# A change to a kernel

A Trainium2 kernel in Tile for eight cores. Each change is traced through the code before it is run; then its result is given, and at the end why.

## The inputs

From the reference program:

~~~python
kernel_name = 'mk_adaln_d1_jaxref_r8_2b9be3'
~~~

The reference program's inputs, by name, type and shape, before any split over the cores:

~~~text
L0_attn_x: bfloat16 [8, 512, 128]
L0_attn_Wq: bfloat16 [128, 128]
L0_attn_bq: bfloat16 [128]
L0_attn_Wk: bfloat16 [128, 128]
L0_attn_bk: bfloat16 [128]
L0_attn_Wv: bfloat16 [128, 128]
L0_attn_bv: bfloat16 [128]
L0_attn_Wp: bfloat16 [128, 128]
L0_attn_bp: bfloat16 [128]
L0_ffn_shared_gate: bfloat16 [256, 128]
L0_ffn_shared_up: bfloat16 [256, 128]
L0_ffn_shared_down: bfloat16 [128, 256]
L0_ffn_gate_w: bfloat16 [8, 128, 256]
L0_ffn_up_w: bfloat16 [8, 128, 256]
L0_ffn_down_w: bfloat16 [8, 256, 128]
L0_ffn_router_w: bfloat16 [8, 128]
L0_ffn_routing_bias: bfloat16 [8]
L0_c: bfloat16 [8, 128]
L0_wmod: bfloat16 [128, 768]
~~~

## The kernel

This version passes the check below.

~~~python
import numpy as np
import ml_dtypes
import concourse.bass as bass
import concourse.tile as tile
from concourse import mybir
from concourse.kernels.custom_comms.mesh import tile_mesh_allgather_device
BF = mybir.dt.bfloat16
FH = mybir.dt.float16
F32 = mybir.dt.float32
ALU = mybir.AluOpType
ACTF = mybir.ActivationFunctionType
ET = mybir.EngineType
AX = mybir.AxisListType
NH = 16
DH = 8
NE = 8
EPS = 1e-5
CHUNKS = ((0, 1), (2, 3))
def input_shard_spec():
    b = ("core_a", "core_b", "hbm")
    return {"L0_attn_x": (b, None, None), "L0_c": (b, None)}
def _consts():
    ident = np.eye(128, dtype=np.float32)
    hm = (np.arange(128)[:, None] // DH == np.arange(NH)[None, :]).astype(np.float32)
    iota = np.broadcast_to(np.arange(NE, dtype=np.float32)[None, :], (128, NE))
    b = np.concatenate([ident, hm, iota], axis=1).astype(ml_dtypes.bfloat16)
    return np.concatenate([ident.astype(np.float16).view(np.uint16), b.view(np.uint16)], axis=1).view(ml_dtypes.bfloat16)
def kernel(tc, ins, outs):
    nc = tc.nc
    out = outs[0]
    V, A, T, G = nc.vector, nc.scalar, nc.tensor, nc.gpsimd
    cst = nc.inline_tensor(_consts(), name="cst")
    with (
        tc.sbuf_pool(name="w", bufs=1) as wp,
        tc.sbuf_pool(name="s", bufs=2) as sp,
        tc.sbuf_pool(name="pt", bufs=3) as pp,
        tc.psum_pool(name="ps", bufs=3) as ps,
        tc.psum_pool(name="ps1", bufs=1) as ps1,
    ):
        x = wp.tile([128, 4, 128], BF, name="x")
        w4 = wp.tile([128, 4, 128], BF, name="w4")
        ct = wp.tile([128, 1], BF, name="ct")
        cs = wp.tile([128, 280], BF, name="cs")
        wmod = wp.tile([128, 768], BF, name="wmod")
        b4 = wp.tile([128, 4], BF, name="b4")
        rw = wp.tile([8, 128], BF, name="rw")
        rbb = wp.tile([128, 8], BF, name="rbb")
        gw = wp.tile([128, 9, 256], BF, name="gw")
        uw = wp.tile([128, 9, 256], BF, name="uw")
        dw = wp.tile([128, 9, 2, 128], BF, name="dw")
        sg = wp.tile([128, 2, 128], BF, name="sg")
        su = wp.tile([128, 2, 128], BF, name="su")
        sd = wp.tile([128, 256], BF, name="sd")
        S = nc.sync
        S.dma_start(out=x[:], in_=ins["L0_attn_x"][0].rearrange("(p j) c -> p j c", j=4))
        A.dma_start(out=ct[:], in_=ins["L0_c"].rearrange("a k -> k a"))
        G.dma_start(out=cs[:], in_=cst[:, :])
        A.dma_start(out=wmod[:], in_=ins["L0_wmod"][:, :])
        S.dma_start(out=w4[:, 0], in_=ins["L0_attn_Wq"][:, :])
        G.dma_start(out=w4[:, 1], in_=ins["L0_attn_Wk"][:, :])
        S.dma_start(out=w4[:, 2], in_=ins["L0_attn_Wv"][:, :])
        G.dma_start(out=w4[:, 3], in_=ins["L0_attn_Wp"][:, :])
        for i, n in enumerate(("bq", "bk", "bv", "bp")):
            S.dma_start(out=b4[:, i : i + 1], in_=ins["L0_attn_" + n][:].unsqueeze(1))
        identh = cs[:, 0:128].bitcast(FH)
        ident = cs[:, 128:256]
        hm = cs[:, 256:272]
        iota = cs[:, 272:280]
        mhalf = wp.tile([128, 4], F32, name="mhalf")
        G.memset(mhalf[:], -0.5)
        eb = wp.tile([128, 4], F32, name="eb")
        G.memset(eb[:], float(np.e))
        onesh = wp.tile([128, 128], FH, name="onesh")
        vaug = wp.tile([128, 4, NH, 9], FH, name="vaug")
        def ln_stats(src, nj, nm):
            st = wp.tile([128, nj, 6], F32, name="st" + nm)
            mv = wp.tile([128, nj, 2], F32, name="mv" + nm)
            for j in range(nj):
                V.bn_stats(st[:, j], src[:, j])
                V.bn_aggr(mv[:, j], st[:, j])
            rs = wp.tile([128, nj], F32, name="rs" + nm)
            V.tensor_scalar(rs[:], mv[:, :, 1], EPS, None, ALU.add)
            G.tensor_tensor(rs[:], rs[:], mhalf[:, 0:nj], ALU.pow)
            return mv, rs
        def ln_T(src, nj, mvrs, sc1, sh, nm, tp):
            mv, rs = mvrs
            xn = wp.tile([128, nj, 128], FH, name="xn" + nm)
            for j in range(nj):
                V.tensor_scalar(xn[:, j], src[:, j], mv[:, j, 0:1], rs[:, j : j + 1], ALU.subtract, ALU.mult)
            for j in range(nj):
                T.transpose(tp[:, j * 128 : (j + 1) * 128], xn[:, j], identh)
            hT = wp.tile([128, nj * 128], FH, name="hT" + nm)
            V.tensor_scalar(hT[:], tp[:, 0 : nj * 128], sc1, sh, ALU.mult, ALU.add)
            return hT
        e1 = wp.tile([128, 1], F32, name="e1")
        A.activation(e1[:], ct[:], ACTF.Exp, scale=-1.0)
        ln1 = ln_stats(x, 4, "1")
        V.tensor_scalar(e1[:], e1[:], 1.0, None, ALU.add)
        V.reciprocal(e1[:], e1[:])
        V.tensor_tensor(e1[:], ct[:], e1[:], ALU.mult)
        cT = wp.tile([128, 2], BF, name="cT")
        V.tensor_copy(cT[:, 0:1], e1[:])
        V.tensor_tensor(cT[:, 1:2], e1[:], cT[:, 0:1], ALU.subtract)
        mps = ps.tile([128, 2, 512], F32, name="mps", tag="S")
        for i in range(6):
            T.matmul(mps[:, 0, 2 * i : 2 * i + 2], wmod[:, i * 128 : (i + 1) * 128], cT[:], start=True, stop=True)
        mod = wp.tile([128, 6], F32, name="mod")
        V.tensor_reduce(mod[:], mps[:, 0, 0:12].rearrange("p (i z) -> p i z", z=2), AX.X, ALU.add)
        V.tensor_scalar(mod[:, 1::3], mod[:, 1::3], 1.0, None, ALU.add)
        sw = wp.tile([128, 4, 128], FH, name="sw")
        A.activation(sw[:, 0:2], w4[:, 0:2], ACTF.Sign)
        A.activation(sw[:, 2:4], w4[:, 2:4], ACTF.Sign)
        al = wp.tile([128, 4], F32, name="al")
        V.tensor_reduce(al[:, 0:2], w4[:, 0:2], AX.X, ALU.add, apply_absolute_value=True)
        V.tensor_scalar(al[:, 0:2], al[:, 0:2], 1.0 / 128, None, ALU.mult)
        bb = wp.tile([128, 4], F32, name="bb")
        V.tensor_copy(bb[:], b4[:])
        wT = wp.tile([128, 4, 128], FH, name="wT")
        wtp = ps.tile([128, 4, 512], FH, name="wtp", tag="S")
        for i in range(3):
            T.transpose(wtp[:, 0, i * 128 : (i + 1) * 128], sw[:, i], identh)
        A.copy(wT[:, 0:3].rearrange("p a b -> p (a b)"), wtp[:, 0, 0:384])
        tp1 = ps.tile([128, 2, 1024], FH, name="tp1", tag="S")
        hT = ln_T(x, 4, ln1, mod[:, 1:2], mod[:, 0:1], "1", tp1[:, 0])
        qk = ps.tile([128, 2, 512], F32, name="qk", tag="S")
        T.matmul(qk[:, 0], wT[:, 0], hT[:], start=True, stop=True)
        T.matmul(qk[:, 1], wT[:, 1], hT[:], start=True, stop=True)
        q = wp.tile([128, 512], FH, name="q")
        k = wp.tile([128, 512], FH, name="k")
        V.tensor_scalar(q[:], qk[:, 0], al[:, 0:1], bb[:, 0:1], ALU.mult, ALU.add)
        A.activation(k[:], qk[:, 1], ACTF.Identity, scale=al[:, 1:2], bias=bb[:, 1:2])
        vps = ps.tile([128, 2, 512], F32, name="vps", tag="S")
        for s in range(4):
            T.matmul(vps[:, 0, s * 128 : (s + 1) * 128], hT[:, s * 128 : (s + 1) * 128], wT[:, 2], start=True, stop=True)
        G.memset(vaug[:], 1.0)
        V.tensor_copy(vaug[:, :, :, 0:8], vps[:, 0].rearrange("p (s h d) -> p s h d", s=4, h=NH))
        qm = [wp.tile([128, NH, len(ch) * 128], FH, name="qm%d" % c) for c, ch in enumerate(CHUNKS)]
        scale = DH ** -0.5
        def mask_head(c, h):
            ch = CHUNKS[c]
            eng = V if (c == 0 and h < 2) or h % 2 == 0 else G
            eng.tensor_scalar(
                qm[c][:, h], q[:, ch[0] * 128 : (ch[-1] + 1) * 128], hm[:, h : h + 1], None, ALU.mult
            )
        def late_loads():
            S.dma_start(out=sg[:], in_=ins["L0_ffn_shared_gate"].rearrange("(p i) h -> p i h", i=2))
            S.dma_start(out=su[:], in_=ins["L0_ffn_shared_up"].rearrange("(p i) h -> p i h", i=2))
            S.dma_start(out=sd[:], in_=ins["L0_ffn_shared_down"][:, :])
            S.dma_start(out=rw[:], in_=ins["L0_ffn_router_w"][:, :])
            S.dma_start(out=rbb[:], in_=ins["L0_ffn_routing_bias"][:].partition_broadcast(128))
            S.dma_start(out=gw[:, 0:8], in_=ins["L0_ffn_gate_w"].rearrange("e h i -> h e i"))
            S.dma_start(out=uw[:, 0:8], in_=ins["L0_ffn_up_w"].rearrange("e h i -> h e i"))
            S.dma_start(out=dw[:, 0:8], in_=ins["L0_ffn_down_w"].rearrange("e (p i) h -> p e i h", i=2))
        late_loads()
        G.memset(onesh[:], 1.0)
        rwT = wp.tile([128, 8], BF, name="rwT")
        gbB = wp.tile([128, 128], F32, name="gbB")
        gabp = wp.tile([128, 2], F32, name="gabp")
        dga = wp.tile([128, 128], FH, name="dga")
        dgb = wp.tile([128, 128], FH, name="dgb")
        def late_prep():
            gg = mod[:, 2::3]
            s2 = wp.tile([128, 2], F32, name="s2")
            V.tensor_scalar(s2[:], gg, 0.0, 2.0, ALU.is_ge, ALU.mult)
            V.scalar_tensor_tensor(gg, gg, -1.0, gg, ALU.mult, ALU.max)
            V.tensor_scalar(gg, gg, 0.25, None, ALU.max)
            V.scalar_tensor_tensor(gg, s2[:], -1.0, gg, ALU.add, ALU.mult)
            V.tensor_reduce(al[:, 2:4], w4[:, 2:4], AX.X, ALU.add, apply_absolute_value=True)
            V.tensor_scalar(al[:, 2:4], al[:, 2:4], 1.0 / 128, None, ALU.mult)
            apg = wp.tile([128, 1], F32, name="apg")
            V.tensor_tensor(apg[:], al[:, 3:4], mod[:, 2:3], ALU.mult)
            V.tensor_scalar(sw[:, 3], sw[:, 3], apg[:], None, ALU.mult)
            V.tensor_tensor(gabp[:, 0:1], mod[:, 2:3], bb[:, 3:4], ALU.mult)
            V.tensor_scalar(gabp[:, 1:2], mod[:, 5:6], 0.5, None, ALU.mult)
            V.tensor_scalar(dga[:], identh, gabp[:, 0:1], None, ALU.mult)
            V.tensor_scalar(dgb[:], identh, gabp[:, 1:2], None, ALU.mult)
            t1 = ps1.tile([128, 1024], FH, name="t1", tag="m")
            T.transpose(t1[:, 0:128], sw[:, 3], identh)
            V.tensor_copy(wT[:, 3], t1[:, 0:128])
            t2 = ps1.tile([128, 512], F32, name="t2", tag="m")
            T.matmul(t2[:, 0:128], onesh[:], dgb[:], start=True, stop=True)
            V.tensor_copy(gbB[:], t2[:, 0:128])
            t3 = ps1.tile([128, 1024], BF, name="t3", tag="m")
            for i in range(2):
                T.transpose(t3[:, i * 128 : (i + 1) * 128], sg[:, i], ident)
                T.transpose(t3[:, 256 + i * 128 : 256 + (i + 1) * 128], su[:, i], ident)
                T.transpose(t3[:, 512 + i * 128 : 512 + (i + 1) * 128], sd[:, i::2], ident)
            T.transpose(t3[:, 768:776], rw[:], ident[0:8, 0:8])
            V.tensor_copy(gw[:, 8], t3[:, 0:256])
            V.tensor_copy(uw[:, 8], t3[:, 256:512])
            V.tensor_copy(dw[:, 8].rearrange("p i h -> p (i h)"), t3[:, 512:768])
            V.tensor_copy(rwT[:], t3[:, 768:776])
        def scale_down():
            for e in (8, 0, 1, 2, 3, 4, 5, 6, 7):
                G.tensor_tensor(dw[:, e], dw[:, e], gbB[:].unsqueeze(1).to_broadcast([128, 2, 128]), ALU.mult)
        def attention(c):
            nj = len(CHUNKS[c])
            hp = 4 // nj
            yps = ps1.tile([128, 512], F32, name="yps%d" % c, tag="y")
            y4 = yps[:, 0 : nj * 144].rearrange("p (j h e) -> p j h e", j=nj, h=NH)
            first = True
            for hg in range(NH // hp):
                for i in range(hp):
                    mask_head(c, hg * hp + i)
                for s2 in range(2):
                    Sp = ps.tile([128, 2, 512], F32, name="S", tag="S")
                    for b in range(2):
                        s = s2 * 2 + b
                        T.matmul(
                            Sp[:, b],
                            k[:, s * 128 : (s + 1) * 128],
                            qm[c][:, hp * hg : hp * hg + hp].rearrange("p h t -> p (h t)"),
                            start=True,
                            stop=True,
                        )
                    P = pp.tile([128, 2, hp, nj, 128], BF, name="P")
                    A.activation(P[:].rearrange("p a b c d -> p (a b c d)"), Sp[:].rearrange("p a b -> p (a b)"), ACTF.Exp, scale=scale)
                    for b in range(2):
                        s = s2 * 2 + b
                        for i in range(hp):
                            h = hp * hg + i
                            for j in range(nj):
                                last = hg == NH // hp - 1 and s == 3 and i == hp - 1 and j == nj - 1
                                T.matmul(y4[:, j, h], P[:, b, i, j], vaug[:, s, h], start=first, stop=last, skip_group_check=True)
                                first = False
            return y4
        def post(c, y4):
            nj = len(CHUNKS[c])
            j0 = CHUNKS[c][0]
            n = nj * 128
            rs = wp.tile([128, nj, NH], F32, name="ysum%d" % c)
            V.reciprocal(rs[:], y4[:, :, :, 8])
            yn = wp.tile([128, nj, 128], FH, name="yn%d" % c)
            V.tensor_tensor(
                yn[:].rearrange("p j (h d) -> p j h d", h=NH),
                y4[:, :, :, 0:8],
                rs[:].unsqueeze(3).to_broadcast([128, nj, NH, 8]),
                ALU.mult,
            )
            ytp = ps1.tile([128, 1024], FH, name="ytp%d" % c, tag="m")
            for j in range(nj):
                T.transpose(ytp[:, j * 128 : (j + 1) * 128], yn[:, j], identh)
            yT = wp.tile([128, n], FH, name="yT%d" % c)
            V.tensor_scalar(yT[:], ytp[:, 0:n], al[:, 2:3], bb[:, 2:3], ALU.mult, ALU.add)
            pps = ps1.tile([128, 4, 128], F32, name="pps%d" % c, tag="m")
            for j in range(nj):
                T.matmul(pps[:, j], ident, x[:, j0 + j], start=True, stop=False)
                T.matmul(pps[:, j], onesh[:], dga[:], start=False, stop=False)
                T.matmul(pps[:, j], yT[:, j * 128 : (j + 1) * 128], wT[:, 3], start=False, stop=True)
            x1 = wp.tile([128, nj, 128], F32, name="x1_%d" % c)
            mvrs = ln_stats(pps, nj, "2%d" % c)
            V.tensor_copy(x1[:], pps[:, 0:nj])
            tp = ps1.tile([128, 1024], FH, name="tp2_%d" % c, tag="m")
            h2T = ln_T(x1, nj, mvrs, mod[:, 4:5], mod[:, 3:4], "2%d" % c, tp)
            lps = ps1.tile([128, 512], F32, name="lps%d" % c, tag="m")
            for j in range(nj):
                T.matmul(lps[:, j * 8 : j * 8 + 8], h2T[:, j * 128 : (j + 1) * 128], rwT[:], start=True, stop=True)
            lg = wp.tile([128, nj, 8], F32, name="lg%d" % c)
            V.tensor_tensor(lg[:], lps[:, 0 : nj * 8].rearrange("p (j e) -> p j e", j=nj), rbb[:].unsqueeze(1).to_broadcast([128, nj, 8]), ALU.add)
            m8 = wp.tile([128, nj, 8], F32, name="m8_%d" % c)
            i8 = wp.tile([128, nj, 8], mybir.dt.uint32, name="i8_%d" % c)
            for j in range(nj):
                V.max(m8[:, j], lg[:, j])
            ng = wp.tile([128, nj, 2], F32, name="ng%d" % c)
            V.tensor_scalar(ng[:], m8[:, :, 0:2], -1.0, None, ALU.mult)
            ex = wp.tile([128, nj, 2], F32, name="ex%d" % c)
            G.tensor_tensor(
                ex[:].rearrange("p j z -> p (j z)"), eb[:, 0 : 2 * nj], ng[:].rearrange("p j z -> p (j z)"), ALU.pow
            )
            for j in range(nj):
                V.max_index(i8[:, j], m8[:, j], lg[:, j])
            i2 = wp.tile([128, nj, 2], F32, name="i2_%d" % c)
            V.tensor_copy(i2[:], i8[:, :, 0:2])
            V.tensor_scalar(ex[:], ex[:], 1.0, None, ALU.add)
            V.reciprocal(ex[:], ex[:])
            sm = wp.tile([128, nj], F32, name="sm%d" % c)
            V.tensor_tensor(sm[:], ex[:, :, 0], ex[:, :, 1], ALU.add)
            V.reciprocal(sm[:], sm[:])
            mn = wp.tile([128, nj, 2], F32, name="mn%d" % c)
            V.tensor_tensor(mn[:], ex[:], sm[:].unsqueeze(2).to_broadcast([128, nj, 2]), ALU.mult)
            w0 = wp.tile([128, nj, 8], FH, name="w0_%d" % c)
            w1 = wp.tile([128, nj, 8], FH, name="w1_%d" % c)
            for j in range(nj):
                V.tensor_scalar(w0[:, j], iota, i2[:, j, 0:1], mn[:, j, 0:1], ALU.is_equal, ALU.mult)
                V.tensor_scalar(w1[:, j], iota, i2[:, j, 1:2], mn[:, j, 1:2], ALU.is_equal, ALU.mult)
            V.tensor_tensor(w0[:], w0[:], w1[:], ALU.add)
            xs = wp.tile([128, 8, n], BF, name="xs%d" % c)
            ne = 4 // nj
            for g in range(8 // ne):
                bps = ps1.tile([128, ne, nj, 128], F32, name="bps", tag="m")
                for i in range(ne):
                    for j in range(nj):
                        e = g * ne + i
                        T.matmul(bps[:, i, j], w0[:, j, e : e + 1].to_broadcast([128, 128]), identh, start=True, stop=True)
                V.tensor_tensor(
                    xs[:, ne * g : ne * g + ne],
                    bps[:].rearrange("p e j t -> p e (j t)"),
                    h2T[:].unsqueeze(1).to_broadcast([128, ne, n]),
                    ALU.mult,
                )
            return x1, h2T, xs
        def ffn(c, x1, h2T, xs):
            nj = len(CHUNKS[c])
            n = nj * 128
            ne = 2 // nj
            order = [8] + list(range(8))
            units = [order[i : i + ne] for i in range(0, 9, ne)]
            hd = wp.tile([128, 9, 2, n], BF, name="hd%d" % c)
            for u, es in enumerate(units):
                m = len(es)
                gu = ps.tile([128, 2, ne, 2, n], F32, name="gu", tag="S")
                for a, e in enumerate(es):
                    for i in range(2):
                        if e == 8:
                            lg, lu = gw[:, 8, i * 128 : (i + 1) * 128], uw[:, 8, i * 128 : (i + 1) * 128]
                            ru = h2T[:]
                        else:
                            lg, lu = gw[:, e, i::2], uw[:, e, i::2]
                            ru = xs[:, e]
                        T.matmul(gu[:, 0, a, i], lg, h2T[:], start=True, stop=True)
                        T.matmul(gu[:, 1, a, i], lu, ru, start=True, stop=True)
                g_ap = gu[:, 0, 0:m].rearrange("p a i t -> p (a i t)")
                u_ap = gu[:, 1, 0:m].rearrange("p a i t -> p (a i t)")
                w = m * 2 * n
                h_ap = hd[:, u * ne : u * ne + m].rearrange("p a i t -> p (a i t)")
                th = sp.tile([128, 512], F32, name="th")
                A.activation(th[:, 0:w], g_ap, ACTF.Tanh, scale=0.5)
                sl = sp.tile([128, 512], BF, name="sl")
                V.scalar_tensor_tensor(sl[:, 0:w], th[:, 0:w], 1.0, g_ap, ALU.add, ALU.mult)
                V.tensor_tensor(h_ap, u_ap, sl[:, 0:w], ALU.mult)
            last = c == len(CHUNKS) - 1
            acc = ps1.tile([128, 4, 128], F32, name="acc%d" % c, tag="y" if last else "m")
            for u, e in enumerate(order):
                for i in range(2):
                    for j in range(nj):
                        T.matmul(
                            acc[:, j],
                            hd[:, u, i, j * 128 : (j + 1) * 128],
                            dw[:, e, i],
                            start=(u == 0 and i == 0 and j == 0),
                            stop=(u == 8 and i == 1 and j == nj - 1),
                            skip_group_check=True,
                        )
            ob = wp.tile([128, n], BF, name="ob%d" % c)
            V.tensor_tensor(ob[:], acc[:, 0:nj].rearrange("p j c -> p (j c)"), x1[:].rearrange("p j c -> p (j c)"), ALU.add)
            every = wp.tile([128, 8, n], BF, name="every%d" % c)
            tile_mesh_allgather_device(tc, every[:], ob[:], "R p f -> S p R f", replica_groups=[list(range(8))])
            j0 = CHUNKS[c][0]
            nc.sync.dma_start(
                out=out.rearrange("b (p j) c -> p b (j c)", j=4)[:, :, j0 * 128 : j0 * 128 + n],
                in_=every[:],
            )
        for c in range(len(CHUNKS)):
            y4 = attention(c)
            if c == 0:
                late_prep()
                scale_down()
            f = post(c, y4)
            ffn(c, *f)
~~~

## The check

Each version is built for the chip and then run in the instruction-level simulator with its race detector on. The run must end, and the outputs must be finite and agree with the reference within bounds. A version can fail by a data race, a semaphore race, a deadlock, NaN or inf, wrong values, a read of memory that it has not written, or a refusal by the build. The simulator fills memory that was never written with NaN and refuses most reads of bytes that still belong to an earlier tile. Tile gives a tile its slot at its first write; tiles of one tag take their slots in the order in which the code first writes them, while other ready work may be reordered; a deadlock over slots is found when the kernel is built.

## Change 1, to the kernel above

~~~diff
--- before.py
+++ after.py
@@ -15,7 +15,7 @@
 DH = 8
 NE = 8
 EPS = 1e-5
-CHUNKS = ((0, 1), (2, 3))
+CHUNKS = ((0, 1), (2,), (3,))
 def input_shard_spec():
     b = ("core_a", "core_b", "hbm")
     return {"L0_attn_x": (b, None, None), "L0_c": (b, None)}
@@ -51,32 +51,23 @@
         sg = wp.tile([128, 2, 128], BF, name="sg")
         su = wp.tile([128, 2, 128], BF, name="su")
         sd = wp.tile([128, 256], BF, name="sd")
+        mhalf = wp.tile([128, 4], F32, name="mhalf")
+        eb = wp.tile([128, 4], F32, name="eb")
+        onesh = wp.tile([128, 128], FH, name="onesh")
+        vaug = wp.tile([128, 4, NH, 9], FH, name="vaug")
+        e1 = wp.tile([128, 1], F32, name="e1")
+        dum = wp.tile([128, 1], F32, name="dum")
         S = nc.sync
-        S.dma_start(out=x[:], in_=ins["L0_attn_x"][0].rearrange("(p j) c -> p j c", j=4))
-        A.dma_start(out=ct[:], in_=ins["L0_c"].rearrange("a k -> k a"))
-        G.dma_start(out=cs[:], in_=cst[:, :])
-        A.dma_start(out=wmod[:], in_=ins["L0_wmod"][:, :])
-        S.dma_start(out=w4[:, 0], in_=ins["L0_attn_Wq"][:, :])
-        G.dma_start(out=w4[:, 1], in_=ins["L0_attn_Wk"][:, :])
-        S.dma_start(out=w4[:, 2], in_=ins["L0_attn_Wv"][:, :])
-        G.dma_start(out=w4[:, 3], in_=ins["L0_attn_Wp"][:, :])
-        for i, n in enumerate(("bq", "bk", "bv", "bp")):
-            S.dma_start(out=b4[:, i : i + 1], in_=ins["L0_attn_" + n][:].unsqueeze(1))
         identh = cs[:, 0:128].bitcast(FH)
         ident = cs[:, 128:256]
         hm = cs[:, 256:272]
         iota = cs[:, 272:280]
-        mhalf = wp.tile([128, 4], F32, name="mhalf")
-        G.memset(mhalf[:], -0.5)
-        eb = wp.tile([128, 4], F32, name="eb")
-        G.memset(eb[:], float(np.e))
-        onesh = wp.tile([128, 128], FH, name="onesh")
-        vaug = wp.tile([128, 4, NH, 9], FH, name="vaug")
         def ln_stats(src, nj, nm):
             st = wp.tile([128, nj, 6], F32, name="st" + nm)
             mv = wp.tile([128, nj, 2], F32, name="mv" + nm)
             for j in range(nj):
                 V.bn_stats(st[:, j], src[:, j])
+            for j in range(nj):
                 V.bn_aggr(mv[:, j], st[:, j])
             rs = wp.tile([128, nj], F32, name="rs" + nm)
             V.tensor_scalar(rs[:], mv[:, :, 1], EPS, None, ALU.add)
@@ -92,56 +83,97 @@
             hT = wp.tile([128, nj * 128], FH, name="hT" + nm)
             V.tensor_scalar(hT[:], tp[:, 0 : nj * 128], sc1, sh, ALU.mult, ALU.add)
             return hT
-        e1 = wp.tile([128, 1], F32, name="e1")
-        A.activation(e1[:], ct[:], ACTF.Exp, scale=-1.0)
-        ln1 = ln_stats(x, 4, "1")
-        V.tensor_scalar(e1[:], e1[:], 1.0, None, ALU.add)
-        V.reciprocal(e1[:], e1[:])
-        V.tensor_tensor(e1[:], ct[:], e1[:], ALU.mult)
-        cT = wp.tile([128, 2], BF, name="cT")
-        V.tensor_copy(cT[:, 0:1], e1[:])
-        V.tensor_tensor(cT[:, 1:2], e1[:], cT[:, 0:1], ALU.subtract)
-        mps = ps.tile([128, 2, 512], F32, name="mps", tag="S")
-        for i in range(6):
-            T.matmul(mps[:, 0, 2 * i : 2 * i + 2], wmod[:, i * 128 : (i + 1) * 128], cT[:], start=True, stop=True)
-        mod = wp.tile([128, 6], F32, name="mod")
-        V.tensor_reduce(mod[:], mps[:, 0, 0:12].rearrange("p (i z) -> p i z", z=2), AX.X, ALU.add)
-        V.tensor_scalar(mod[:, 1::3], mod[:, 1::3], 1.0, None, ALU.add)
-        sw = wp.tile([128, 4, 128], FH, name="sw")
-        A.activation(sw[:, 0:2], w4[:, 0:2], ACTF.Sign)
-        A.activation(sw[:, 2:4], w4[:, 2:4], ACTF.Sign)
-        al = wp.tile([128, 4], F32, name="al")
-        V.tensor_reduce(al[:, 0:2], w4[:, 0:2], AX.X, ALU.add, apply_absolute_value=True)
-        V.tensor_scalar(al[:, 0:2], al[:, 0:2], 1.0 / 128, None, ALU.mult)
-        bb = wp.tile([128, 4], F32, name="bb")
-        V.tensor_copy(bb[:], b4[:])
-        wT = wp.tile([128, 4, 128], FH, name="wT")
-        wtp = ps.tile([128, 4, 512], FH, name="wtp", tag="S")
-        for i in range(3):
-            T.transpose(wtp[:, 0, i * 128 : (i + 1) * 128], sw[:, i], identh)
-        A.copy(wT[:, 0:3].rearrange("p a b -> p (a b)"), wtp[:, 0, 0:384])
-        tp1 = ps.tile([128, 2, 1024], FH, name="tp1", tag="S")
-        hT = ln_T(x, 4, ln1, mod[:, 1:2], mod[:, 0:1], "1", tp1[:, 0])
-        qk = ps.tile([128, 2, 512], F32, name="qk", tag="S")
-        T.matmul(qk[:, 0], wT[:, 0], hT[:], start=True, stop=True)
-        T.matmul(qk[:, 1], wT[:, 1], hT[:], start=True, stop=True)
-        q = wp.tile([128, 512], FH, name="q")
-        k = wp.tile([128, 512], FH, name="k")
-        V.tensor_scalar(q[:], qk[:, 0], al[:, 0:1], bb[:, 0:1], ALU.mult, ALU.add)
-        A.activation(k[:], qk[:, 1], ACTF.Identity, scale=al[:, 1:2], bias=bb[:, 1:2])
-        vps = ps.tile([128, 2, 512], F32, name="vps", tag="S")
-        for s in range(4):
-            T.matmul(vps[:, 0, s * 128 : (s + 1) * 128], hT[:, s * 128 : (s + 1) * 128], wT[:, 2], start=True, stop=True)
-        G.memset(vaug[:], 1.0)
-        V.tensor_copy(vaug[:, :, :, 0:8], vps[:, 0].rearrange("p (s h d) -> p s h d", s=4, h=NH))
+        scale = DH ** -0.5
         qm = [wp.tile([128, NH, len(ch) * 128], FH, name="qm%d" % c) for c, ch in enumerate(CHUNKS)]
-        scale = DH ** -0.5
+        masked = set()
         def mask_head(c, h):
+            if (c, h) in masked:
+                return
+            masked.add((c, h))
             ch = CHUNKS[c]
-            eng = V if (c == 0 and h < 2) or h % 2 == 0 else G
+            eng = G if h % 4 == 3 and (c > 0 or h > 4) else V
             eng.tensor_scalar(
                 qm[c][:, h], q[:, ch[0] * 128 : (ch[-1] + 1) * 128], hm[:, h : h + 1], None, ALU.mult
             )
+        with tc.manual_schedule(engines={ET.Activation, ET.DVE, ET.Pool, ET.PE}):
+            S.dma_start(out=x[:], in_=ins["L0_attn_x"][0].rearrange("(p j) c -> p j c", j=4))
+            A.dma_start(out=ct[:], in_=ins["L0_c"].rearrange("a k -> k a"))
+            G.dma_start(out=cs[:], in_=cst[:, :])
+            S.dma_start(out=w4[:, 0], in_=ins["L0_attn_Wq"][:, :])
+            S.dma_start(out=w4[:, 1], in_=ins["L0_attn_Wk"][:, :])
+            S.dma_start(out=wmod[:], in_=ins["L0_wmod"][:, :])
+            G.dma_start(out=w4[:, 2], in_=ins["L0_attn_Wv"][:, :])
+            G.memset(mhalf[:], -0.5)
+            G.memset(eb[:], float(np.e))
+            G.memset(vaug[:, :, :, 8:9], 1.0)
+            G.memset(onesh[:], 1.0)
+            for i, n in enumerate(("bq", "bk", "bv", "bp")):
+                S.dma_start(out=b4[:, i : i + 1], in_=ins["L0_attn_" + n][:].unsqueeze(1))
+            S.dma_start(out=w4[:, 3], in_=ins["L0_attn_Wp"][:, :])
+            A.activation(e1[:], ct[:], ACTF.Exp, scale=-1.0)
+            mv1, rs1 = ln_stats(x, 4, "1")
+            V.tensor_scalar(e1[:], e1[:], 1.0, None, ALU.add)
+            V.reciprocal(e1[:], e1[:])
+            V.tensor_tensor(e1[:], ct[:], e1[:], ALU.mult)
+            cT = wp.tile([128, 2], BF, name="cT")
+            V.tensor_copy(cT[:, 0:1], e1[:])
+            V.tensor_tensor(cT[:, 1:2], e1[:], cT[:, 0:1], ALU.subtract)
+            sw = wp.tile([128, 4, 128], FH, name="sw")
+            A.activation(sw[:, 0:2], w4[:, 0:2], ACTF.Sign)
+            al = wp.tile([128, 4], F32, name="al")
+            V.tensor_reduce(al[:, 0:2], w4[:, 0:2], AX.X, ALU.add, apply_absolute_value=True)
+            V.tensor_scalar(al[:, 0:2], al[:, 0:2], 1.0 / 128, None, ALU.mult)
+            wT = wp.tile([128, 4, 128], FH, name="wT")
+            wtp = ps.tile([128, 4, 512], FH, name="wtp", tag="S")
+            for i in range(2):
+                T.transpose(wtp[:, 0, i * 128 : (i + 1) * 128], sw[:, i], identh)
+            A.copy(wT[:, 0:2].rearrange("p a b -> p (a b)"), wtp[:, 0, 0:256])
+            mps = ps.tile([128, 2, 512], F32, name="mps", tag="S")
+            for i in range(6):
+                T.matmul(mps[:, 0, 2 * i : 2 * i + 2], wmod[:, i * 128 : (i + 1) * 128], cT[:], start=True, stop=True)
+            mod = wp.tile([128, 6], F32, name="mod")
+            V.tensor_reduce(mod[:], mps[:, 0, 0:12].rearrange("p (i z) -> p i z", z=2), AX.X, ALU.add)
+            V.tensor_scalar(mod[:, 1::3], mod[:, 1::3], 1.0, None, ALU.add)
+            nm1 = wp.tile([128, 4], F32, name="nm1")
+            V.scalar_tensor_tensor(nm1[:], mv1[:, :, 0], -1.0, rs1[:], ALU.mult, ALU.mult)
+            xn = wp.tile([128, 4, 128], FH, name="xn")
+            for j in range(4):
+                if j % 2:
+                    A.activation(xn[:, j], x[:, j], ACTF.Identity, scale=rs1[:, j : j + 1], bias=nm1[:, j : j + 1])
+                else:
+                    V.tensor_scalar(xn[:, j], x[:, j], mv1[:, j, 0:1], rs1[:, j : j + 1], ALU.subtract, ALU.mult)
+            tp1 = ps.tile([128, 2, 1024], FH, name="tp1", tag="S")
+            for j in range(4):
+                T.transpose(tp1[:, j // 2, (j % 2) * 128 : (j % 2) * 128 + 128], xn[:, j], identh)
+            hT = wp.tile([128, 512], FH, name="hT")
+            V.tensor_scalar(hT[:, 0:256], tp1[:, 0, 0:256], mod[:, 1:2], mod[:, 0:1], ALU.mult, ALU.add)
+            A.activation(hT[:, 256:512], tp1[:, 1, 0:256], ACTF.Identity, scale=mod[:, 1:2], bias=mod[:, 0:1])
+            bb = wp.tile([128, 4], F32, name="bb")
+            G.tensor_copy(bb[:], b4[:])
+            q = wp.tile([128, 512], FH, name="q")
+            k = wp.tile([128, 512], FH, name="k")
+            kp = ps.tile([128, 2, 512], F32, name="kp", tag="S")
+            qp = ps.tile([128, 2, 512], F32, name="qp", tag="S")
+            T.matmul(kp[:, 0, 0:256], wT[:, 1], hT[:, 0:256], start=True, stop=True)
+            T.matmul(qp[:, 0, 0:256], wT[:, 0], hT[:, 0:256], start=True, stop=True)
+            T.matmul(kp[:, 1, 0:256], wT[:, 1], hT[:, 256:512], start=True, stop=True)
+            T.matmul(qp[:, 1, 0:256], wT[:, 0], hT[:, 256:512], start=True, stop=True)
+            A.activation(k[:, 0:256], kp[:, 0, 0:256], ACTF.Identity, scale=al[:, 1:2], bias=bb[:, 1:2])
+            V.tensor_scalar(q[:, 0:256], qp[:, 0, 0:256], al[:, 0:1], bb[:, 0:1], ALU.mult, ALU.add)
+            A.activation(k[:, 256:512], kp[:, 1, 0:256], ACTF.Identity, scale=al[:, 1:2], bias=bb[:, 1:2])
+            A.activation(sw[:, 2:4], w4[:, 2:4], ACTF.Sign)
+            for h in range(4):
+                mask_head(0, h)
+            V.tensor_scalar(q[:, 256:512], qp[:, 1, 0:256], al[:, 0:1], bb[:, 0:1], ALU.mult, ALU.add)
+        def make_v():
+            t0 = ps1.tile([128, 1024], FH, name="t0", tag="m")
+            for i in range(2):
+                T.transpose(t0[:, i * 128 : (i + 1) * 128], sw[:, 2 + i], identh)
+            V.tensor_copy(wT[:, 2:4].rearrange("p a b -> p (a b)"), t0[:, 0:256])
+            vps = ps1.tile([128, 512], F32, name="vps", tag="m")
+            for s in range(4):
+                T.matmul(vps[:, s * 128 : (s + 1) * 128], hT[:, s * 128 : (s + 1) * 128], wT[:, 2], start=True, stop=True)
+            V.tensor_copy(vaug[:, :, :, 0:8], vps[:].rearrange("p (s h d) -> p s h d", s=4, h=NH))
         def late_loads():
             S.dma_start(out=sg[:], in_=ins["L0_ffn_shared_gate"].rearrange("(p i) h -> p i h", i=2))
             S.dma_start(out=su[:], in_=ins["L0_ffn_shared_up"].rearrange("(p i) h -> p i h", i=2))
@@ -151,8 +183,6 @@
             S.dma_start(out=gw[:, 0:8], in_=ins["L0_ffn_gate_w"].rearrange("e h i -> h e i"))
             S.dma_start(out=uw[:, 0:8], in_=ins["L0_ffn_up_w"].rearrange("e h i -> h e i"))
             S.dma_start(out=dw[:, 0:8], in_=ins["L0_ffn_down_w"].rearrange("e (p i) h -> p e i h", i=2))
-        late_loads()
-        G.memset(onesh[:], 1.0)
         rwT = wp.tile([128, 8], BF, name="rwT")
         gbB = wp.tile([128, 128], F32, name="gbB")
         gabp = wp.tile([128, 2], F32, name="gabp")
@@ -169,36 +199,56 @@
             V.tensor_scalar(al[:, 2:4], al[:, 2:4], 1.0 / 128, None, ALU.mult)
             apg = wp.tile([128, 1], F32, name="apg")
             V.tensor_tensor(apg[:], al[:, 3:4], mod[:, 2:3], ALU.mult)
-            V.tensor_scalar(sw[:, 3], sw[:, 3], apg[:], None, ALU.mult)
+            wpg = wp.tile([128, 128], FH, name="wpg")
+            V.tensor_scalar(wpg[:], sw[:, 3], apg[:], None, ALU.mult)
             V.tensor_tensor(gabp[:, 0:1], mod[:, 2:3], bb[:, 3:4], ALU.mult)
             V.tensor_scalar(gabp[:, 1:2], mod[:, 5:6], 0.5, None, ALU.mult)
             V.tensor_scalar(dga[:], identh, gabp[:, 0:1], None, ALU.mult)
             V.tensor_scalar(dgb[:], identh, gabp[:, 1:2], None, ALU.mult)
             t1 = ps1.tile([128, 1024], FH, name="t1", tag="m")
-            T.transpose(t1[:, 0:128], sw[:, 3], identh)
+            T.transpose(t1[:, 0:128], wpg[:], identh)
             V.tensor_copy(wT[:, 3], t1[:, 0:128])
+            yield
             t2 = ps1.tile([128, 512], F32, name="t2", tag="m")
             T.matmul(t2[:, 0:128], onesh[:], dgb[:], start=True, stop=True)
             V.tensor_copy(gbB[:], t2[:, 0:128])
+            yield
             t3 = ps1.tile([128, 1024], BF, name="t3", tag="m")
             for i in range(2):
                 T.transpose(t3[:, i * 128 : (i + 1) * 128], sg[:, i], ident)
                 T.transpose(t3[:, 256 + i * 128 : 256 + (i + 1) * 128], su[:, i], ident)
                 T.transpose(t3[:, 512 + i * 128 : 512 + (i + 1) * 128], sd[:, i::2], ident)
             T.transpose(t3[:, 768:776], rw[:], ident[0:8, 0:8])
+            yield
             V.tensor_copy(gw[:, 8], t3[:, 0:256])
             V.tensor_copy(uw[:, 8], t3[:, 256:512])
             V.tensor_copy(dw[:, 8].rearrange("p i h -> p (i h)"), t3[:, 512:768])
             V.tensor_copy(rwT[:], t3[:, 768:776])
+            yield
+            scale_down()
         def scale_down():
             for e in (8, 0, 1, 2, 3, 4, 5, 6, 7):
                 G.tensor_tensor(dw[:, e], dw[:, e], gbB[:].unsqueeze(1).to_broadcast([128, 2, 128]), ALU.mult)
-        def attention(c):
+        def attention(c, res):
             nj = len(CHUNKS[c])
             hp = 4 // nj
             yps = ps1.tile([128, 512], F32, name="yps%d" % c, tag="y")
             y4 = yps[:, 0 : nj * 144].rearrange("p (j h e) -> p j h e", j=nj, h=NH)
-            first = True
+            pend = None
+            def av(P, hg, s2):
+                for b in range(2):
+                    s = s2 * 2 + b
+                    for i in range(hp):
+                        h = hp * hg + i
+                        for j in range(nj):
+                            T.matmul(
+                                y4[:, j, h],
+                                P[:, b, i, j],
+                                vaug[:, s, h],
+                                start=(hg == 0 and s == 0 and i == 0 and j == 0),
+                                stop=(hg == NH // hp - 1 and s == 3 and i == hp - 1 and j == nj - 1),
+                                skip_group_check=True,
+                            )
             for hg in range(NH // hp):
                 for i in range(hp):
                     mask_head(c, hg * hp + i)
@@ -215,16 +265,13 @@
                         )
                     P = pp.tile([128, 2, hp, nj, 128], BF, name="P")
                     A.activation(P[:].rearrange("p a b c d -> p (a b c d)"), Sp[:].rearrange("p a b -> p (a b)"), ACTF.Exp, scale=scale)
-                    for b in range(2):
-                        s = s2 * 2 + b
-                        for i in range(hp):
-                            h = hp * hg + i
-                            for j in range(nj):
-                                last = hg == NH // hp - 1 and s == 3 and i == hp - 1 and j == nj - 1
-                                T.matmul(y4[:, j, h], P[:, b, i, j], vaug[:, s, h], start=first, stop=last, skip_group_check=True)
-                                first = False
-            return y4
-        def post(c, y4):
+                    if pend is not None:
+                        av(*pend)
+                    pend = (P, hg, s2)
+                    yield
+            av(*pend)
+            res.append(y4)
+        def post(c, y4, res):
             nj = len(CHUNKS[c])
             j0 = CHUNKS[c][0]
             n = nj * 128
@@ -240,6 +287,7 @@
             ytp = ps1.tile([128, 1024], FH, name="ytp%d" % c, tag="m")
             for j in range(nj):
                 T.transpose(ytp[:, j * 128 : (j + 1) * 128], yn[:, j], identh)
+            yield
             yT = wp.tile([128, n], FH, name="yT%d" % c)
             V.tensor_scalar(yT[:], ytp[:, 0:n], al[:, 2:3], bb[:, 2:3], ALU.mult, ALU.add)
             pps = ps1.tile([128, 4, 128], F32, name="pps%d" % c, tag="m")
@@ -247,16 +295,21 @@
                 T.matmul(pps[:, j], ident, x[:, j0 + j], start=True, stop=False)
                 T.matmul(pps[:, j], onesh[:], dga[:], start=False, stop=False)
                 T.matmul(pps[:, j], yT[:, j * 128 : (j + 1) * 128], wT[:, 3], start=False, stop=True)
+            yield
             x1 = wp.tile([128, nj, 128], F32, name="x1_%d" % c)
             mvrs = ln_stats(pps, nj, "2%d" % c)
             V.tensor_copy(x1[:], pps[:, 0:nj])
+            yield
             tp = ps1.tile([128, 1024], FH, name="tp2_%d" % c, tag="m")
             h2T = ln_T(x1, nj, mvrs, mod[:, 4:5], mod[:, 3:4], "2%d" % c, tp)
+            res.append((x1, h2T))
+            yield
             lps = ps1.tile([128, 512], F32, name="lps%d" % c, tag="m")
             for j in range(nj):
                 T.matmul(lps[:, j * 8 : j * 8 + 8], h2T[:, j * 128 : (j + 1) * 128], rwT[:], start=True, stop=True)
             lg = wp.tile([128, nj, 8], F32, name="lg%d" % c)
             V.tensor_tensor(lg[:], lps[:, 0 : nj * 8].rearrange("p (j e) -> p j e", j=nj), rbb[:].unsqueeze(1).to_broadcast([128, nj, 8]), ALU.add)
+            yield
             m8 = wp.tile([128, nj, 8], F32, name="m8_%d" % c)
             i8 = wp.tile([128, nj, 8], mybir.dt.uint32, name="i8_%d" % c)
             for j in range(nj):
@@ -271,6 +324,7 @@
                 V.max_index(i8[:, j], m8[:, j], lg[:, j])
             i2 = wp.tile([128, nj, 2], F32, name="i2_%d" % c)
             V.tensor_copy(i2[:], i8[:, :, 0:2])
+            yield
             V.tensor_scalar(ex[:], ex[:], 1.0, None, ALU.add)
             V.reciprocal(ex[:], ex[:])
             sm = wp.tile([128, nj], F32, name="sm%d" % c)
@@ -284,7 +338,9 @@
                 V.tensor_scalar(w0[:, j], iota, i2[:, j, 0:1], mn[:, j, 0:1], ALU.is_equal, ALU.mult)
                 V.tensor_scalar(w1[:, j], iota, i2[:, j, 1:2], mn[:, j, 1:2], ALU.is_equal, ALU.mult)
             V.tensor_tensor(w0[:], w0[:], w1[:], ALU.add)
+            yield
             xs = wp.tile([128, 8, n], BF, name="xs%d" % c)
+            res.append(xs)
             ne = 4 // nj
             for g in range(8 // ne):
                 bps = ps1.tile([128, ne, nj, 128], F32, name="bps", tag="m")
@@ -298,8 +354,11 @@
                     h2T[:].unsqueeze(1).to_broadcast([128, ne, n]),
                     ALU.mult,
                 )
-            return x1, h2T, xs
-        def ffn(c, x1, h2T, xs):
+                if g % 2:
+                    yield
+        def ffn(c, res):
+            x1, h2T = res[0]
+            xs = res[1]
             nj = len(CHUNKS[c])
             n = nj * 128
             ne = 2 // nj
@@ -328,6 +387,7 @@
                 sl = sp.tile([128, 512], BF, name="sl")
                 V.scalar_tensor_tensor(sl[:, 0:w], th[:, 0:w], 1.0, g_ap, ALU.add, ALU.mult)
                 V.tensor_tensor(h_ap, u_ap, sl[:, 0:w], ALU.mult)
+                yield
             last = c == len(CHUNKS) - 1
             acc = ps1.tile([128, 4, 128], F32, name="acc%d" % c, tag="y" if last else "m")
             for u, e in enumerate(order):
@@ -350,10 +410,25 @@
                 out=out.rearrange("b (p j) c -> p b (j c)", j=4)[:, :, j0 * 128 : j0 * 128 + n],
                 in_=every[:],
             )
-        for c in range(len(CHUNKS)):
-            y4 = attention(c)
-            if c == 0:
-                late_prep()
-                scale_down()
-            f = post(c, y4)
-            ffn(c, *f)
+        def late():
+            late_loads()
+            make_v()
+            yield
+            yield from late_prep()
+        def back(c, y4):
+            res = []
+            yield from post(c, y4, res)
+            yield from ffn(c, res)
+        bg = [late()]
+        def step():
+            for g in list(bg):
+                if next(g, 0) == 0:
+                    bg.remove(g)
+        with tc.manual_schedule(engines={ET.Activation}):
+            for c in range(len(CHUNKS)):
+                res = []
+                for _ in attention(c, res):
+                    step()
+                bg.insert(0, back(c, res[0]))
+            while bg:
+                step()
~~~

### Trace

1. The diff in order.
 - `CHUNKS` becomes three chunks, with nj = 2, 1, 1.
 - Tile declarations move up. `dum` is new. The loads move.
 - `ln_stats` splits its loop.
 - The setup moves into a block that manually schedules ACT, DVE, Pool and PE. It gains `nm1`, `kp`, `qp`, split `hT`/`q`/`k`, and a `masked` set.
 - `make_v` fills `wT[:, 2:4]` and `vaug` through tag "m".
 - `late_prep` becomes a generator with a new `wpg`.
 - `attention` delays its AV matmuls by one trip (`pend`). `post` and `ffn` yield.
 - The driver interleaves generators through `step()`, with ACT manual.

2. Setup, in-order engines. Could a fixed order form a cycle?
 - PE: `wtp` transposes, `mps`, `tp1` transposes, `kp`/`qp`.
 - ACT: the `ct` load, Exp, Sign, copy to `wT`, `xn` for j = 1 and 3, upper `hT`, k, k, Sign.
 - DVE: stats, `e1`, `cT`, `al`, `mod`, `nm1`, `xn` for j = 0 and 2, lower `hT`, q, four masks, upper q.
 - Pool: loads, memsets, pow on `rs`, `bb`.
 - DVE's `mod` waits on PE's `mps`, which needs `cT`, earlier on DVE. The copy waits on transposes that need `sw[:, 0:2]`, earlier on ACT. `nm1` waits on Pool's pow, which needs DVE's earlier add and Pool's own earlier memset of `mhalf`. `k` needs `bb`, from Pool and four loads on the unscheduled SP.
 - Every edge points backward, so there is no cycle.

3. Tag "S" has three slots of two banks: `wtp`, `mps`, `tp1`, then `kp` in the first and `qp` in the second. `kp` needs `wtp` released by `A.copy(wT[:, 0:2]...`, issued before. `qp` needs `mps` released by the `mod` reduction, also before. PSUM is 3×2 + 2 = 8 banks, exactly full. `tp1[:, j // 2, ...]` puts j = 0,1 in one 2 KiB bank and j = 2,3 in the next, so DVE and ACT read different banks. `kp` and `qp` halves likewise lie at whole-bank steps, and the Trainium skill's PSUM page places collisions within one bank and quadrant.

4. First writers of moved reads.
 - `vaug`: `G.memset(vaug[:, :, :, 8:9], 1.0)` covers column 8; `make_v` covers 0:8.
 - Is `vaug` read too early? Attention(0), trip 1 has `pend` None, then yields; `step()` runs `late_loads()` and `make_v()`. Trip 2 emits the first `av`. The writer is traced first.
 - `sw[:, 2:4]` comes from the block's last Sign. `wT[:, 3]` is written by `make_v` and overwritten by `late_prep` before `post`.
 - `mask_head(0, h)` for h = 0..3 reads `q[:, 0:256]`, already written; for h = 3, c = 0 the test `h > 4` fails, so DVE runs it in that order.
 - Chunk 1 reads `q[:, 256:384]` and chunk 2 `q[:, 384:512]`, both from the second q instruction.
 - `dum` is never accessed, so no unwritten bytes are read.

5. Generator endings. Does `next(g, 0) == 0` drop a live generator? A bare yield returns None, which is not equal to 0; only exhaustion returns the default. `late` takes six calls: `make_v`; t1; t2; t3 transposes; t3 copies; `scale_down`. Attention(0) gives 8×2 = 16 steps, so `late` ends before `post(0)` is created. `rwT`, `dga` and `gw[:, 8]` are therefore written first.

6. Tag "y", one slot. `yps1` is first written by `av` in trip 2 of attention(1). The step after trip 1 runs `post(0)` to its first yield, including both reads of `y4`. The same holds for `yps2` with `post(1)`. `acc2` uses "y" after `post(2)` has read `yps2`. Closed.

7. Tag "m", one slot shared by coroutines: can a held tile wait on a later one?
 - Attention(1) has 4×2 = 8 steps. `back(0)` passes its seven early yields, and step 8 does bps groups 0 and 1.
 - Attention(2), step 1: `back(1)` writes `ytp1` and yields with its reader untraced; then `back(0)` writes bps groups 2 and 3 in the same slot. The first write of bps group 2 must wait for `ytp1` to be released.
 - The reader is `V.tensor_scalar(yT[:], ytp[:, 0:n], al..., bb...)`, one step later in the code. It needs only `ytp1`, `al` and `bb`. This block pins ACT alone, so DVE may run it ahead of the blocked bps multiply. The slot order `ytp1`, bps 2, bps 3, `pps1` holds no backward need.

8. Other tiles held over a yield. `pps1` is written in attention(2) step 2 while `back(0)` does FFN unit 0, which takes no "m". In the final loop, `ytp2` and `pps2` are held in steps 1 and 2 while `back(1)` and `back(0)` do `gu` units. `back(0)` reaches `acc0` at its 19th call, final step 3, after `back(2)` has read `pps2`. `acc1` comes at final step 6, when `back(2)` holds nothing in "m". No cycle.

9. Pinned ACT order with "S" and P. Could a Tanh ahead of an Exp block it? Tanh needs `gu`, which needs `xs` and earlier bps tiles; none needs a later Exp. P has three slots and at most two live, since `av` for trip t is traced in trip t+1. Closed.

10. nj = 1 shapes. hp = 4: `Sp[:, b]` takes 4×128 = 512 columns. bps is [128,4,1,128], one bank. In `ffn`, ne = 2: `gu[:, a]` is 2×2×128 = 512 fp32, one bank. Units are [8,0], [1,2], [3,4], [5,6], [7]; the last has m = 1, w = 256. `hd` is filled at u·ne, and the accumulation reads `hd[:, u]` by position in `order`, so they agree. Output columns are 0:256, 256:384, 384:512, complete.

11. Accumulation bits. `av` starts only at hg = 0, s = 0, i = 0, j = 0, emitted first; the PSUM page says the start clears the whole bank's bits, so later heads overwrite, then add. Interleaved matmuls go to other banks. New Pool operands (`bb`, `b4`) are SBUF, as Pool requires.

12. Weighing. No step leaves a fault. The riskiest access is bps group 2 taking the "m" slot from `ytp1` before its reader is traced; the `yT` line closes it, being ready on an unpinned engine. What remains uncertain is the gather helper under pinned ACT, whose body is not printed. A pass is forecast.

Verdict before the run: it passes the check (chance of passing: 82 in 100).

### Result

The version passed the check.

## Why change 1 passed

A near version read memory that it had not written, or went out of bounds:

~~~text
concourse.bass_interp.WorkerFailure: Worker process crashed during simulation: 1 (exit code 1), 2 (exit code 1), 3 (exit code 1), 4 (exit code 1), 5 (exit code 1), 6 (exit code 1), 7 (exit code 1), 8 (exit code 1)
Worker 1 raised RuntimeError: Attempt to read data for sbuf tensor vaug_126 (id: 23) accessed memory that's partially uninitialized
(The other workers' errors are in this exception's `raised`, and on stderr.)
~~~

From that version to this one:

~~~diff
--- before.py
+++ after.py
@@ -235,5 +235,19 @@
             yps = ps1.tile([128, 512], F32, name="yps%d" % c, tag="y")
             y4 = yps[:, 0 : nj * 144].rearrange("p (j h e) -> p j h e", j=nj, h=NH)
-            first = True
+            pend = None
+            def av(P, hg, s2):
+                for b in range(2):
+                    s = s2 * 2 + b
+                    for i in range(hp):
+                        h = hp * hg + i
+                        for j in range(nj):
+                            T.matmul(
+                                y4[:, j, h],
+                                P[:, b, i, j],
+                                vaug[:, s, h],
+                                start=(hg == 0 and s == 0 and i == 0 and j == 0),
+                                stop=(hg == NH // hp - 1 and s == 3 and i == hp - 1 and j == nj - 1),
+                                skip_group_check=True,
+                            )
             for hg in range(NH // hp):
                 for i in range(hp):
@@ -252,13 +266,9 @@
                     P = pp.tile([128, 2, hp, nj, 128], BF, name="P")
                     A.activation(P[:].rearrange("p a b c d -> p (a b c d)"), Sp[:].rearrange("p a b -> p (a b)"), ACTF.Exp, scale=scale)
-                    for b in range(2):
-                        s = s2 * 2 + b
-                        for i in range(hp):
-                            h = hp * hg + i
-                            for j in range(nj):
-                                last = hg == NH // hp - 1 and s == 3 and i == hp - 1 and j == nj - 1
-                                T.matmul(y4[:, j, h], P[:, b, i, j], vaug[:, s, h], start=first, stop=last, skip_group_check=True)
-                                first = False
+                    if pend is not None:
+                        av(*pend)
+                    pend = (P, hg, s2)
                     yield
+            av(*pend)
             res.append(y4)
         def post(c, y4, res):
~~~

The change moves the V projection out of the setup into `make_v`, which a background generator runs. The easiest place to break is the order between `V.tensor_copy(vaug[:, :, :, 0:8], ...)` and the first matmul that reads `vaug[:, s, h]`. The early `G.memset(vaug[:, :, :, 8:9], 1.0)` now fills column 8 only, where the old memset filled the whole tile.

`make_v` is traced only when attention(0) first yields and `step()` advances `late()`. In the near version the AV matmuls stood before that `yield`, so the first trip read `vaug[:, s, h]` with columns 0:8 unwritten. Its message says so: sbuf tensor `vaug_126` is "partially uninitialized".

In this version `if pend is not None:` skips AV on the first trip and `pend = (P, hg, s2)` holds it back. The first `av(*pend)` is issued in the second trip, after `make_v` has been traced, so Tile records a read after the write. The deciding rule comes from the code and the message: Tile derives dependencies from accesses as they are traced, so a reader traced ahead of its writer gets no wait for it. The closing `av(*pend)` after the loops supplies the last trip.

On a chip. No chip run of this version is shown, and a pass in the simulator leaves that open.

The trace in hindsight. The forecast was right. The deciding step is 4: trip 1 has `pend` None, the first `step()` runs `make_v`, and only trip 2 emits `av`.

The counts in step 8 hold. `back(0)` yields seven times before the bps loop, twice in it and nine times in `ffn`, so `acc0` comes on its 19th call. Eight calls fall in attention(1) and eight in attention(2), so that call is in final step 3, where `back(2)` runs first and reads `pps2`. `back(1)` yields seven times before the bps loop, once in it and five times in `ffn`, so `acc1` comes on its 14th call, in final step 6.

Step 12's doubt about the unprinted gather helper under pinned ACT is settled for the simulator.

To carry over. When a producer moves into a generator advanced at a consumer's `yield`, check that its write is traced before the consumer's first read, and that this write and any early memset together still cover every byte read.
